# A change to a kernel

A Trainium2 kernel in raw Bass. Each change is traced through the code before it is run; then its result is given, and at the end why.

## The inputs

The reference program's inputs, by name, type and shape:

~~~text
x: float32 [1024, 512]
src: int32 [33792]
dst: int32 [33792]
edge_attr_128: float32 [33792, 128]
L0_gnn_weight: float32 [512, 512]
L0_gnn_bias: float32 [512]
L1_gnn_W1: float32 [512, 640]
L1_gnn_b1: float32 [512]
L1_gnn_W2: float32 [512, 512]
L1_gnn_b2: float32 [512]
L1_gnn_W_ih: float32 [1536, 512]
L1_gnn_W_hh: float32 [1536, 512]
L1_gnn_b_ih: float32 [1536]
L1_gnn_b_hh: float32 [1536]
L1_gnn_gamma: float32 [512]
L1_gnn_beta: float32 [512]
L1_gnn_run_mean: float32 [512]
L1_gnn_run_var: float32 [512]
L2_gnn_W: float32 [512, 1536]
L3_gnn_wc: float32 [512, 512]
L3_gnn_wn: float32 [512, 512]
L3_gnn_bias: float32 [512]
~~~

## The kernel

This version passes the check below. Parts that the changes do not touch are left out, as marked.

~~~python
from contextlib import ExitStack
import concourse.bass as bass
from concourse import mybir
ALU = mybir.AluOpType
ACT = mybir.ActivationFunctionType
F32 = mybir.dt.float32
F32R = mybir.dt.float32r
F16 = mybir.dt.float16
BF16 = mybir.dt.bfloat16
I32 = mybir.dt.int32
U16 = mybir.dt.uint16
AX_X = mybir.AxisListType.X
P = 128
KB = 256
EPS = 1e-5
FAR = 1.0e6
BIG = 1.0e30
TINY = 1.0e-30
def gnn_kernel(nc, x, x_t, src_t, dst_t, attr_t, w0, b0, w1h_t, w1e_t, b1, w2_t, b2, wih_t, whh_t,
               bih, bhh, gamma, beta, run_mean, run_var, wqkv, wc, wn, b3, out):
    N, D = x.shape
    EA, E = attr_t.shape
    NB = N // P
    KD = D // P
    SUPER = 2
    TILES = E // P
    SUPERS = TILES // SUPER
    RING = 4
    NV = -(-(SUPERS + NB - 1) // RING) * RING
    TURNS = NV // RING
    NT = NV * SUPER
    CLEARED = 4 ** RING
    H = 8
    DH = D // H
    assert EA == P and TILES * P == E and TILES % SUPER == 0 and SUPER == 2 and N == 2 * 512 and D == 512
    p_dram = nc.dram_tensor("messages_dram", [N, D], F32, kind="Internal").ap()
    qk_dram = nc.dram_tensor("queries_keys_dram", [4, D, N], F32, kind="Internal").ap()
    with ExitStack() as ctx:
        def sb(name, shape, dt):
            return ctx.enter_context(nc.sbuf_tensor(name, shape, dt))
        def sem(name):
            return ctx.enter_context(nc.semaphore(name))
        base = -(-nc.sbuf_base // 64) * 64
        arena = sb("arena", [P, 190 * KB], F32)
        def fast(name, kb, shape):
            return nc.alloc_sbuf_tensor_at(name, shape, F32R, offset=base + int(kb * 1024))
        def at(kb, size_kb):
            return arena[:, int(kb * KB):int((kb + size_kb) * KB)]
        def rows(kb, n, width):
            return at(kb, n * width / KB).rearrange("p (a b) -> p a b", a=n)
# ... lines 51 to 61 left out
        adj_r = fast("adj_r", 116, [P, NB, N])
# ... lines 63 to 65 left out
        oh_dst = at(180, 2).bitcast(BF16).rearrange("p (k t n) -> p k t n", k=2, t=4)
        iota_i = at(186, 4).bitcast(I32)
        edge_i = at(126, 3)[:, 0:2 * TILES].bitcast(I32).rearrange("p (a t) -> p a t", a=2)
        dst_f, src_f, plan_t = (at(kb, 2)[:, 0:NT].rearrange("p (v j) -> p v j", j=SUPER) for kb in (129, 131, 133))
        tile_f, is_k = at(135, 1)[:, 0:NV], at(136, 1)[:, 0:NV]
        w1h_s = rows(148, KD, D)
        p_s = rows(156, 4, D)
        w1e_s = at(186, 2)
        w2_s = rows(166, KD, D)
        agg = rows(92, NB, D)
        attr_s = rows(108, RING, SUPER * P)
# ... lines 77 to 112 left out
        ident = sb("ident", [P, P], F32)
        ones = sb("ones", [P, P], F32)
        node_h = sb("node_h", [P, N], F16)
        node_f = sb("node_f", [P, P], F32)
        visit_f = sb("visit_f", [P, NV], F32)
        dst_v = sb("dst_v", [P, NV, SUPER], F32)
        src_v = sb("src_v", [P, NV, SUPER], F32)
        src_i = sb("src_i", [P, NV, SUPER], I32)
        rel = sb("rel", [P, NV, SUPER], F32)
        blk = sb("blk", [P, NV], F32)
        end_f = sb("end_f", [P, NB], F32)
        end_i = sb("end_i", [P, NB], I32)
        turn_f = sb("turn_f", [P, TURNS], F32)
        turn_i = sb("turn_i", [P, TURNS], I32)
        last_i = sb("last_i", [P, NV], I32)
        ends_s = sb("ends_s", [P, 2, 2, 4], F32)
        zero_s = sb("zero_s", [P, 1], F32)
        ones_r = sb("ones_r", [P, 2], F32R)
        blk_i = sb("blk_i", [P, NV], I32)
        tile_i = sb("tile_i", [P, NV], I32)
        below = sb("below", [P, NB], F32)
        first_i = sb("first_i", [P, NB], I32)
        first_f = sb("first_f", [P, NB], F32)
        hits = sb("hits", [P, 1], F32)
        covered = sb("covered", [P, 1], F32)
        open_f = sb("open_f", [P, 1], F32)
        open_p = sb("open_p", [P, 1], F32)
        rounds_f = sb("rounds_f", [P, 1], F32)
        rounds_i = sb("rounds_i", [P, 1], I32)
        idx = sb("idx", [P, RING, SUPER], I32)
        eps_s = sb("eps_s", [P, 1], F32)
        dinv = sb("dinv", [P, NB], F32)
# ... lines 145 to 151 left out
        wide = sb("wide", [P, NB], F32)
        wide_n = sb("wide_n", [P, 1], F32)
        wide_i = sb("wide_i", [P, 1], I32)
        b2_row = sb("b2_row", [1, D], F32)
        b3_s = sb("b3_s", [P, D], F32)
        low = sb("low", [P, H * NB], F32)
        den = sb("den", [P, H * NB], F32)
        rden = sb("rden", [P, H * NB], F32)
        ps = ctx.enter_context(nc.psum_tensor("ps", [P, 8, 512], F32))
        ps_flat = ps[:, :, :].rearrange("p a n -> p (a n)")
        phase = sem("phase")
        s_edges, s_x, s_xt, s_w0, s_bias, s_w1h, s_w1e, s_w2 = (sem(f"loaded_{n}") for n in
            ("edges", "x", "xt", "w0", "bias", "w1h", "w1e", "w2"))
# ... lines 165 to 170 left out
        dve_step = sem("dve_step")
# ... lines 172 to 175 left out
        below_set, below_sum, hits_set, hits_sum = (sem(n) for n in ("below_set", "below_sum", "hits_set", "hits_sum"))
# ... lines 177 to 181 left out
        sup_mm, sup_out = sem("sup_mm"), sem("sup_out")
        seed_mm, onehot_set, count_mm, count_free, ct_set, tables_set, edge_tables_set = (sem(n) for n in
            ("seed_mm", "onehot_set", "count_mm", "count_free", "ct_set", "tables_set", "edge_tables_set"))
        adj_set, deg_mm, dinv_std, dinv_set, sup_scaled = (sem(n) for n in ("adj_set", "deg_mm", "dinv_std", "dinv_set", "sup_scaled"))
        sup_split = sem("sup_split")
        l0_mm, y_set, var_set, std_set, x_set = (sem(n) for n in ("l0_mm", "y_set", "var_set", "std_set", "x_set"))
        t_mm, t_out, p_mm, p_out = (sem(n) for n in ("t_mm", "t_out", "p_mm", "p_out"))
        attr_mm, pre_set, hi_set, lo_set, edge_hot, agg_mm, agg_free, agg_out = (sem(n) for n in
            ("attr_mm", "pre_set", "hi_set", "lo_set", "edge_hot", "agg_mm", "agg_free", "agg_out"))
        row_mm, row_out, mt_mm, mt_out, gate_mm, rz_pre, rz_set, n_pre, n_set, gate_free, bn_std = (sem(n) for n in
            ("row_mm", "row_out", "mt_mm", "mt_out", "gate_mm", "rz_pre", "rz_set", "n_pre", "n_set", "gate_free", "bn_std"))
# ... lines 193 to 204 left out
        def end_phase(eng, n):
            eng.drain().then_inc(phase, 1)
            eng.wait_ge(phase, 4 * n)
        def group(g):
            return g // (2 * KD), g % (2 * KD) // 2, g % 2
        def three_passes(pe, bank, k, a_hi, a_lo, b_hi, b_lo, start, stop):
            pe.matmul(bank, a_hi, b_hi, start=start, stop=False)
            pe.matmul(bank, a_hi, b_lo, start=False, stop=False)
            return pe.matmul(bank, a_lo, b_hi, start=False, stop=stop)
        def rounds(eng, body):
            eng.wait_ge(plan_set, 1)
            n = eng.value_load(rounds_i[0:1, 0:1], min_val=1, max_val=NB)
            with eng.Fori(0, NB) as r:
                with eng.If(r < n):
                    body(r)
        block = ctx.enter_context(nc.Block())
        @block.sync
        def _(sp):
            sp.dma_start(edge_i[:, 0, :], dst_t).then_inc(s_edges, 16)
            sp.dma_start(edge_i[:, 1, :], src_t).then_inc(s_edges, 16)
            sp.dma_start(w0_s, w0.rearrange("(k p) n -> p k n", p=P)).then_inc(s_w0, 16)
            sp.dma_start(xt, x_t.rearrange("(k p) n -> p k n", p=P)).then_inc(s_xt, 16)
            sp.dma_start(xn, x.rearrange("(b p) n -> p b n", p=P)).then_inc(s_x, 16)
            for dest, vec in ((b0_s, b0), (b1_s, b1), (brz_s, bih[0:2 * D]), (bhh_rz, bhh[0:2 * D]),
                              (bin_s, bih[2 * D:3 * D]), (bhn_s, bhh[2 * D:3 * D]), (bn_a, gamma),
                              (bn_b, beta), (mean_s, run_mean), (var_s, run_var), (b3_s[:], b3)):
                sp.dma_start(dest, vec.partition_broadcast(P)).then_inc(s_bias, 16)
            sp.dma_start(b2_row[:], b2.rearrange("(a n) -> a n", a=1)).then_inc(s_bias, 16)
            sp.dma_start(w1h_s, w1h_t.rearrange("(k p) n -> p k n", p=P)).then_inc(s_w1h, 16)
            sp.wait_ge(const_set, 7)
            sp.dma_start(w1e_s, w1e_t).then_inc(s_w1e, 16)
            for i in range(NB):
                sp.wait_ge(p_out, i + 1)
                sp.dma_start(p_dram[i * P:(i + 1) * P, :], p_s[:, i % 4, :]).then_inc(s_pw[i % 4], 16)
            sp.wait_ge(phase, 8)
            def edge_round(r):
                with sp.Fori(0, TURNS) as turn:
                    for u in range(RING):
                        v = turn * RING + u
                        first = sp.value_load(tile_i[0:1, bass.ds(v, 1)], min_val=0, max_val=SUPERS - 1)
                        sp.wait_ge(attr_mm, r * NT + v * SUPER + 2)
                        sp.dma_start(attr_s[:, u, :], attr_t[:, bass.ds(first * (SUPER * P), SUPER * P)])\
                          .then_inc(s_attr[u], 16)
# ... lines 248 to 285 left out
        def _(pool):
            pool.memset(ident[:], 0.0).then_inc(pool_step, 1)
            pool.iota(iota_i, pattern=[[1, N]], base=0, channel_multiplier=0).then_inc(pool_step, 1)
            pool.memset(ones[:], 1.0).then_inc(const_set, 1)
            pool.memset(eps_s[:], EPS).then_inc(const_set, 1)
            pool.memset(zero_s[:], 0.0).then_inc(const_set, 1)
# ... lines 292 to 294 left out
            pool.tensor_copy(node_f[:], iota_i[:, 0:P]).then_inc(const_set, 1)
            pool.tensor_copy(visit_f[:], iota_i[:, 0:NV]).then_inc(const_set, 1)
            pool.tensor_copy(node_h[:], iota_i).then_inc(const_set, 1)
            pool.wait_ge(s_x, 16)
            pool.wait_ge(s_bias, 12 * 16)
            for i in range(NB):
                pool.tensor_tensor(xn[:, i, :], xn[:, i, :], b0_s, ALU.add).then_inc(xb_set, 1)
            pool.tensor_tensor(brz_s, brz_s, bhh_rz, ALU.add).then_inc(xb_set, 1)
# ... lines 303 to 341 left out
            def split(whole, hi, lo, half_set, split_set):
                for k in range(KD):
                    pool.tensor_copy(hi[k][:], whole[:, k, :]).then_inc(half_set, 1)
                for k in range(KD):
                    pool.wait_ge(half_set, k + 1)
                    pool.tensor_tensor(lo[:, k, :], whole[:, k, :], hi[k][:].bitcast(F32), ALU.subtract)\
                        .then_inc(split_set, 1)
# ... lines 349 to 361 left out
        def _(act):
            def layer_std(n):
                act.wait_ge(var_set, n + 1)
                act.activation(std[:, n:n + 1], mv[:, n, 1:2], ACT.Sqrt, bias=eps_s[:, 0:1]).then_inc(std_set, 1)
            def turned(n, dest, bank):
                act.wait_ge(t_mm, n + 1)
                i = n % NB
                act.activation(dest[:, :, i * P:(i + 1) * P],
                               ps[:, bank, :].rearrange("p (k n) -> p k n", k=KD), ACT.Copy).then_inc(t_out, 1)
# ... lines 371 to 373 left out
            def place(b):
                return ps[:, 2 * (b % 4):2 * (b % 4) + 2, :].rearrange("p a n -> p (a n)")
            act.wait_ge(seed_mm, 1)
            for b in range(4):
                act.activation(place(b), zero_s[:, 0:1].broadcast_to([P, N]), ACT.Copy).then_inc(count_free, 1)
            act.wait_ge(plan_set, 1)
            for b in range(NB):
                end = act.value_load(end_i[0:1, b:b + 1], min_val=0, max_val=NB * NV)
                act.wait_ge(count_mm, end + RING)
                act.activation(ct[:, b, :], place(b), ACT.Copy, accum_out=indeg[:, b:b + 1]).then_inc(ct_set, 1)
                act.activation(adj_r[:, b, :], place(b), ACT.Sign).then_inc(adj_set, 1)
                if b < 4:
                    act.wait_ge(ct_set, b + 1)
                    act.wait_ge(adj_set, b + 1)
                    act.activation(place(b), zero_s[:, 0:1].broadcast_to([P, N]), ACT.Copy).then_inc(count_free, 1)
            end_phase(act, 1)
            act.wait_ge(deg_mm, 1)
            act.activation(dinv[:], ps[:, 7, 0:2 * NB].rearrange("p (i c) -> p i c", c=2)[:, :, 0], ACT.Sqrt)\
               .then_inc(dinv_std, 1)
            act.wait_ge(dinv_set, 1)
            for b in range(NB):
                act.activation(sup_hi[:, b, :], sup[:, b, :], ACT.Copy, scale=dinv[:, b:b + 1]).then_inc(sup_scaled, 1)
            for i in range(NB + 2):
                if i < NB:
# ... lines 398 to 402 left out
            for b in range(4):
                act.activation(ps[:, 4 + b, :], zero_s[:, 0:1].broadcast_to([P, D]), ACT.Copy).then_inc(agg_free, 1)
            def relu_round(r):
                def flush(v, b):
                    act.wait_ge(agg_mm, r * NT + v * SUPER + SUPER + 8)
                    act.sem_inc(act_round, 1)
                    bank = ps[:, bass.ds(b % 4 + 4, 1), :].rearrange("p a n -> p (a n)")
                    act.activation(arena[:, bass.ds(b * D + 92 * KB, D)], bank, ACT.Copy).then_inc(agg_out, 1)
                    act.wait_ge(agg_out, b + 1)
                    act.sem_inc(act_round, 1)
                    act.activation(bank, zero_s[:, 0:1].broadcast_to([P, D]), ACT.Copy).then_inc(agg_free, 1)
# ... lines 414 to 429 left out
            for b in range(NB):
                turned(NB + b, agg_t, b % 2)
            act.activation(var_s, var_s, ACT.Sqrt, bias=eps_s[:, 0:1]).then_inc(bn_std, 1)
            for c in range(2):
                act.wait_ge(row_mm, c + 1)
                act.activation(indeg_row[0:1, c * 512:(c + 1) * 512], ps[0:1, 2 + c, :], ACT.Copy).then_inc(row_out, 1)
            for g in range(2 * KD):
                act.wait_ge(mt_mm, g + 1)
# ... lines 438 to 469 left out
            def exps(u):
                act.wait_ge(s_low, u + 1)
                act.activation(logit[:, u % 2, :], logit[:, u % 2, :], ACT.Exp, bias=low[:, u:u + 1], scale=-1.0)\
                   .then_inc(s_exp, 1)
            def prob_out(u):
                for c in range(2):
                    act.wait_ge(s_tr, 2 * u + c + 1)
                    if u >= 2:
                        act.wait_ge(s_pv, u - 1)
                    act.activation(prob_t[:, u % 2, c * 512:(c + 1) * 512], ps[:, 4 + c, :], ACT.Copy)\
                       .then_inc(s_tout, 1)
            U = H * NB
# ... lines 482 to 500 left out
        def _(pe):
            def turn_block(n, source, bank, free=None):
                for k in range(KD):
                    mm = pe.transpose(ps[:, bank, k * P:(k + 1) * P], source[:, n % NB, k * P:(k + 1) * P], ident[:])
                mm.then_inc(t_mm, 1)
            pe.wait_ge(const_set, 7)
            pe.wait_ge(below_set, NB - 1)
            pe.matmul(ps[:, 6, 0:NB - 1], ones[:], below[:, 0:NB - 1], start=True, stop=True).then_inc(below_sum, 1)
            pe.wait_ge(s_w0, 16)
            pe.wait_ge(s_xt, 16)
            for i in range(NB):
                if i >= 4:
                    pe.wait_ge(sup_out, i - 3)
                for k in range(KD):
                    mm = pe.matmul(ps[:, i % 4, :], xt[:, k, i * P:(i + 1) * P], w0_s[:, k, :],
                                   start=(k == 0), stop=(k == KD - 1))
                mm.then_inc(sup_mm, 1)
            pe.wait_ge(hits_set, 1)
            pe.matmul(ps[:, 7, 0:1], ones[:], hits[:], start=True, stop=True).then_inc(hits_sum, 1)
            pe.sem_inc(count_mm, RING)
            pe.wait_ge(sup_out, NB)
            pe.wait_ge(hits_sum, 2)
            for bank in range(8):
                mm = pe.matmul(ps[:, bank, :], ident[:], w0_s[:, 0, :], start=True, stop=True)
# ... lines 525 to 544 left out
            rounds(pe, count_round)
            end_phase(pe, 1)
            pe.wait_ge(adj_set, 2 * NB)
            for i in range(NB):
                for b in range(NB):
                    mm = pe.matmul(ps[:, 7, 2 * i:2 * i + 2], adj_r[:, b, i * P:(i + 1) * P], ones_r[:],
                                   start=(b == 0), stop=(b == NB - 1))
            pe.wait_ge(wide_set, 1)
            pe.matmul(ps[:, 7, 2 * NB:2 * NB + 1], ones[:], wide_n[:], start=True, stop=True).then_inc(deg_mm, 1)
            pe.wait_ge(s_w1h, 16)
            for i in range(NB + 4):
                if i < NB:
# ... lines 557 to 580 left out
            end_phase(pe, 2)
            pe.sem_inc(attr_mm, 8)
            pe.sem_inc(agg_mm, 8)
            pe.wait_ge(s_w1e, 16)
            for bank in range(4, 8):
                mm = pe.matmul(ps[:, bank, :], ident[:], xt[:, 0, 0:512], start=True, stop=True)
            mm.then_inc(seed_mm, 1)
            def edge_round(r):
                def attr_products(turn, n):
                    t = r * NT + turn * (RING * SUPER) + n
                    slot = n // SUPER % RING
                    if n % SUPER == 0:
                        pe.wait_ge(s_attr[slot], (r * TURNS + turn + n // (RING * SUPER)) * 16 + 16)
                    pe.wait_ge(pre_set, t + 5)
                    pe.matmul(ps[:, n % 4, :], attr_s[:, slot, (n % SUPER) * P:(n % SUPER + 1) * P], w1e_s,
                              start=True, stop=True).then_inc(attr_mm, 1)
                def body(turn, last):
                    for n in range(RING * SUPER):
# ... lines 599 to 624 left out
            for b in range(NB):
                mm = pe.transpose(ps[0:1, 2 + b // 4, (b % 4) * P:(b % 4 + 1) * P], indeg[:, b:b + 1], ident[:])
                if b % 4 == 3:
                    mm.then_inc(row_mm, 1)
            pe.wait_ge(s_w2, 16)
            pe.wait_ge(s_bias, 12 * 16)
            pe.wait_ge(t_out, 2 * NB)
            for g in range(2 * KD):
                c, m = g // KD, g % KD
                if g >= 4:
                    pe.wait_ge(mt_out, g - 3)
                for k in range(KD):
                    pe.matmul(ps[:, 4 + g % 4, :], w2_s[:, k, m * P:(m + 1) * P], agg_t[:, k, c * 512:(c + 1) * 512],
                              start=(k == 0), stop=False)
                pe.wait_ge(row_out, c + 1)
                pe.matmul(ps[:, 4 + g % 4, :], b2_row[0:1, m * P:(m + 1) * P], indeg_row[0:1, c * 512:(c + 1) * 512],
                          start=False, stop=True).then_inc(mt_mm, 1)
            pe.wait_ge(s_whh, 16)
            pe.wait_ge(s_wih, 32)
# ... lines 644 to 699 left out
            def scores(u):
                h, i = u // NB, u % NB
                if u >= 2:
                    pe.wait_ge(s_low, u - 1)
                if i == 0:
                    pe.wait_ge(s_head[h % 2], 64 * (h // 2 + 1))
                for c in range(2):
                    for a in range(2):
                        mm = pe.matmul(ps[:, 2 * (u % 2) + c, :], q_h[h % 2][:, i * P:(i + 1) * P],
                                       k_h[h % 2][:, a, c * 512:(c + 1) * 512], start=(a == 0), stop=(a == 1))
                mm.then_inc(s_mm, 1)
            def turn_probs(u):
                pe.wait_ge(s_prob, u + 1)
                for b in range(NB):
                    if b % 4 == 0 and u >= 1:
                        pe.wait_ge(s_tout, 2 * u - 1 + b // 4)
                    mm = pe.transpose(ps[:, 4 + b // 4, (b % 4) * P:(b % 4 + 1) * P],
                                      prob[:, u % 2, b * P:(b + 1) * P], ident[:])
                    if b % 4 == 3:
                        mm.then_inc(s_tr, 1)
            def weigh(u):
                h, i = u // NB, u % NB
                if i == 0 and h >= 2:
                    pe.wait_ge(s_att, h - 1)
                for b in range(NB):
                    if b % 4 == 0:
                        pe.wait_ge(s_tout, 2 * u + 1 + b // 4)
                    mm = pe.matmul(ps[:, 6 + h % 2, i * DH:(i + 1) * DH], prob_t[:, u % 2, b * P:(b + 1) * P],
                                   v_s[:, b, h * DH:(h + 1) * DH], start=(b == 0), stop=(b == NB - 1))
                mm.then_inc(s_pv, 1)
            U = H * NB
# ... lines 731 to 778 left out
        def _(dve):
            done = [0]
            def link(ins):
                done[0] += 1
                ins.then_inc(dve_step, 1)
                dve.wait_ge(dve_step, done[0])
            def norm_stats(n):
                link(dve.bn_stats(stats[:, n, :], y_s[:, n % 2, :]))
                dve.bn_aggr(mv[:, n, :], stats[:, n, :]).then_inc(var_set, 1)
            def norm_apply(n):
                dve.wait_ge(std_set, n + 1)
                link(dve.reciprocal(rstd[:, n:n + 1], std[:, n:n + 1]))
                dve.tensor_scalar(xn[:, n % NB, :], y_s[:, n % 2, :], mv[:, n, 0:1], rstd[:, n:n + 1],
                                  ALU.subtract, ALU.mult).then_inc(x_set, 1)
            flat = lambda t: t[:, :, :].rearrange("p v j -> p (v j)")
            dve.memset(flat(dst_f)[:, TILES:NT], FAR)
            dve.memset(flat(src_f)[:, TILES:NT], 0.0)
            dve.wait_ge(s_edges, 32)
            link(dve.tensor_copy(flat(dst_f)[:, 0:TILES], edge_i[:, 0, :]))
            link(dve.tensor_copy(flat(src_f)[:, 0:TILES], edge_i[:, 1, :]))
            for b in range(1, NB):
                dve.tensor_scalar(flat(rel), flat(dst_f), float(b * P), 0.0, ALU.is_lt, ALU.add,
                                  accum_out=below[:, b - 1:b]).then_inc(below_set, 1)
                dve.wait_ge(below_set, b)
            dve.wait_ge(below_sum, 1)
            link(dve.tensor_copy(first_i[:, 0:NB - 1], ps[:, 6, 0:NB - 1]))
            link(dve.tensor_scalar(first_i[:, 0:NB - 1], first_i[:, 0:NB - 1], (SUPER * P).bit_length() - 1, None,
                                   ALU.logical_shift_right))
            link(dve.tensor_copy(first_f[:, 0:NB - 1], first_i[:, 0:NB - 1]))
            dve.wait_ge(const_set, 7)
            for b in range(1, NB):
                link(dve.tensor_scalar(first_f[:, b - 1:b], first_f[:, b - 1:b], float(SUPERS - 1), float(b),
                                       ALU.min, ALU.add))
            link(dve.tensor_scalar(blk[:], visit_f[:], first_f[:, 0:1], None, ALU.is_ge))
            for b in range(2, NB):
                link(dve.scalar_tensor_tensor(blk[:], visit_f[:], first_f[:, b - 1:b], blk[:], ALU.is_ge, ALU.add))
            link(dve.memset(dst_v[:], 0.0))
            link(dve.memset(src_v[:], 0.0))
            for b in range(NB):
                link(dve.tensor_scalar(is_k, blk[:], float(b), None, ALU.is_equal))
                mask = is_k[:, b:NV].unsqueeze(2).broadcast_to([P, NV - b, SUPER])
                for a_f, a_v in ((dst_f, dst_v), (src_f, src_v)):
                    link(dve.tensor_tensor(plan_t[:, b:NV, :], a_f[:, 0:NV - b, :], mask, ALU.mult))
                    link(dve.tensor_tensor(a_v[:, b:NV, :], a_v[:, b:NV, :], plan_t[:, b:NV, :], ALU.add))
            blk_b = blk[:].unsqueeze(2).broadcast_to([P, NV, SUPER])
            link(dve.scalar_tensor_tensor(rel[:], blk_b, -float(P), dst_v[:], ALU.mult, ALU.add))
            link(dve.tensor_scalar(flat(plan_t), flat(rel), 0.0, None, ALU.is_ge))
            dve.scalar_tensor_tensor(flat(plan_t), flat(rel), float(P), flat(plan_t), ALU.is_lt, ALU.mult,
                                     accum_out=hits[:]).then_inc(hits_set, 1)
            dve.wait_ge(hits_sum, 1)
            link(dve.tensor_scalar(covered[:], ps[:, 7, 0:1], float(E), None, ALU.is_equal))
            link(dve.tensor_scalar(open_f[:], covered[:], -1.0, 1.0, ALU.mult, ALU.add))
            link(dve.tensor_scalar(open_p[:], open_f[:], -float(P), None, ALU.mult))
            link(dve.tensor_scalar(rounds_f[:], open_f[:], float(NB - 1), 1.0, ALU.mult, ALU.add))
            link(dve.tensor_copy(rounds_i[:], rounds_f[:]))
            for a_f, a_v in ((dst_f, dst_v), (src_f, src_v)):
                link(dve.tensor_scalar(flat(a_v), flat(a_v), covered[:, 0:1], None, ALU.mult))
                link(dve.scalar_tensor_tensor(flat(a_v), flat(a_f), open_f[:, 0:1], flat(a_v), ALU.mult, ALU.add))
            link(dve.tensor_scalar(end_f[:, 0:NB - 1], first_f[:, 0:NB - 1], covered[:, 0:1], None, ALU.mult))
            link(dve.tensor_scalar(end_f[:, NB - 1:NB], covered[:], float(NV), None, ALU.mult))
            for b in range(NB):
                link(dve.scalar_tensor_tensor(end_f[:, b:b + 1], open_f[:], float((b + 1) * NV), end_f[:, b:b + 1],
                                              ALU.mult, ALU.add))
            link(dve.tensor_copy(end_i[:], end_f[:]))
            link(dve.tensor_scalar(blk[:], blk[:], covered[:, 0:1], None, ALU.mult))
            link(dve.memset(is_k[:, 0:2], 0.0))
            link(dve.tensor_tensor(is_k[:, 2:NV], blk[:, 1:NV - 1], blk[:, 0:NV - 2], ALU.subtract))
            link(dve.tensor_scalar(tile_f, blk[:], 1.0, None, ALU.add))
            link(dve.tensor_tensor(is_k[:, 2:NV], is_k[:, 2:NV], tile_f[:, 0:NV - 2], ALU.mult))
            link(dve.tensor_copy(last_i[:], is_k))
            link(dve.tensor_copy(blk_i[:], blk[:]))
            by_turn = lambda t: t[:, 0:NV].rearrange("p (n u) -> p n u", u=RING)
            link(dve.tensor_scalar(tile_f, blk[:], 4.0, -4.0, ALU.is_ge, ALU.mult))
            link(dve.tensor_tensor(tile_f, tile_f, blk[:], ALU.add))
# ... lines 853 to 855 left out
                                              ALU.mult, ALU.add))
            link(dve.tensor_copy(turn_i[:], turn_f[:]))
            link(dve.tensor_copy(ones_r[:], ones[:, 0:2]))
            link(dve.tensor_tensor(tile_f, visit_f[:], blk[:], ALU.subtract))
            link(dve.tensor_scalar(tile_f, tile_f, float(SUPERS - 1), None, ALU.min))
            link(dve.tensor_copy(tile_i[:], tile_f))
            link(dve.tensor_copy(src_i[:], src_v[:]))
            def start_tables():
                link(dve.scalar_tensor_tensor(rel[:], blk_b, -float(P), dst_v[:], ALU.mult, ALU.add))
            def next_tables(tables_set, steps):
                dve.tensor_scalar(rel[:], rel[:], open_p[:, 0:1], None, ALU.add).then_inc(tables_set, 1)
                dve.wait_ge(tables_set, steps + 2)
                dve.sem_inc(rounds_done, 1)
# ... lines 869 to 872 left out
            def count_round(r):
                with dve.Fori(0, TURNS) as turn:
                    for n in range(RING):
# ... lines 876 to 878 left out
                        for j in range(SUPER):
# ... lines 880 to 883 left out
                            ins = dve.tensor_scalar(oh_src[:, n, j, :], node_h[:], ends_s[:, n // 2, 1, t:t + 1], None,
                                                    ALU.is_equal)
                        ins.then_inc(onehot_set, 1)
                dve.wait_ge(dst_hot, r * NV + NV)
                dve.wait_ge(onehot_set, r * NV + NV)
# ... lines 889 to 891 left out
            for b in range(NB):
                diag = adj_r[:, b, b * P:(b + 1) * P]
                dve.tensor_tensor(diag, diag.bitcast(F32), ident[:], ALU.add).then_inc(adj_set, 1)
            dve.tensor_scalar(wide[:], indeg[:], 4096.0, 0.0, ALU.is_gt, ALU.add, accum_out=wide_n[:]).then_inc(wide_set, 1)
            dve.wait_ge(dinv_std, 1)
            dve.reciprocal(dinv[:], dinv[:]).then_inc(dinv_set, 1)
            dve.tensor_copy(wide_i[:], ps[:, 7, 2 * NB:2 * NB + 1])
            dve.wait_ge(dinv_set, 1)
            for b in range(NB):
                dve.wait_ge(sup_scaled, b + 1)
                dve.scalar_tensor_tensor(sup_lo[:, b, :], sup[:, b, :], dinv[:, b:b + 1], sup_hi[:, b, :].bitcast(F32),
                                         ALU.mult, ALU.subtract).then_inc(sup_split, 1)
            dve.wait_ge(xb_set, NB + 1)
            def messages(n):
                dve.wait_ge(p_mm, n + 1)
                if n >= 4:
                    dve.wait_ge(s_pw[n % 4], 16)
                dve.tensor_tensor(p_s[:, n % 4, :], ps[:, 6 + n % 2, :], b1_s, ALU.add).then_inc(p_out, 1)
# ... lines 910 to 927 left out
                def one_hots(turn, k):
                    t = r * NT + turn * (RING * SUPER) + 4 * k
                    dve.wait_ge(agg_mm, t + 4)
                    where = rel[:, bass.ds(turn * RING + k * (4 // SUPER), 4 // SUPER), :]
                    dve.tensor_tensor(oh_edge[:, k % 2, :, :], node_f[:].unsqueeze(1).broadcast_to([P, 4, P]),
                                      where.rearrange("p v j -> p (v j)").unsqueeze(2).broadcast_to([P, 4, P]),
                                      ALU.is_equal).then_inc(edge_hot, 1)
                def add(turn, n):
                    t = r * NT + turn * (RING * SUPER) + n
                    w = n // SUPER
                    dve.wait_ge(attr_mm, t + 9)
                    if n % SUPER == 0:
                        dve.wait_ge(s_gath[w % RING], (r * TURNS + turn + w // RING) * 32 + 32)
                    dve.tensor_tensor(msg[:, n % 4, :], ps[:, n % 4, :], gath[:, w % RING, n % SUPER, :], ALU.add)\
                       .then_inc(pre_set, 1)
                def low_part(turn, n):
                    t = r * NT + turn * (RING * SUPER) + n
                    dve.wait_ge(hi_set, t + 1)
                    dve.scalar_tensor_tensor(msg_lo[:, n % 4, :], msg[:, n % 4, :], 0.0, msg_hi[:, n % 4, :].bitcast(F32),
                                             ALU.max, ALU.subtract).then_inc(lo_set, 1)
                def body(turn, last):
                    for n in range(RING * SUPER):
                        if n % 4 == 0:
                            one_hots(turn, n // 4)
                        if n + 1 < RING * SUPER or not last:
                            add(turn, n + 1)
                        low_part(turn, n)
# ... lines 955 to 991 left out
            def turned_low(n, x_hi, x_lo, x_out):
                dve.wait_ge(t_out, n + 1)
                i = n % NB
                c = slice(i * P, (i + 1) * P)
                dve.tensor_tensor(x_lo[:, :, c], ps[:, i % 2, :].rearrange("p (k n) -> p k n", k=KD),
                                  x_hi[:, :, c].bitcast(F32), ALU.subtract).then_inc(x_out, 1)
# ... lines 998 to 1013 left out
            def lowest(u):
                dve.wait_ge(s_mm, u + 1)
                if u >= 2:
                    dve.wait_ge(s_prob, u - 1)
                dve.tensor_tensor_reduce(out=logit[:, u % 2, :],
                                         in0=ps[:, 2 * (u % 2):2 * (u % 2) + 2, :].rearrange("p a n -> p (a n)"),
                                         in1=no_edge[:, u % NB, :], scale=1.0, scalar=3.0e38, op0=ALU.add,
                                         op1=ALU.min, accum_out=low[:, u:u + 1]).then_inc(s_low, 1)
            def probs(u):
                dve.wait_ge(s_exp, u + 1)
                if u >= 2:
                    dve.wait_ge(s_tr, 2 * u - 2)
                dve.scalar_tensor_tensor(prob[:, u % 2, :], logit[:, u % 2, :], 1.0, cnt_n[:, u % NB, :], ALU.mult,
                                         ALU.mult, accum_out=den[:, u:u + 1]).then_inc(s_prob, 1)
            def head_out(h):
                dve.wait_ge(s_pv, NB * (h + 1))
                c = slice(h * NB, (h + 1) * NB)
                link(dve.tensor_scalar(rden[:, c], den[:, c], TINY, None, ALU.max))
                link(dve.reciprocal(rden[:, c], rden[:, c]))
                dve.tensor_tensor(att[:, :, h * DH:(h + 1) * DH], ps[:, 6 + h % 2, :].rearrange("p (i f) -> p i f", i=NB),
                                  rden[:, c].unsqueeze(2).broadcast_to([P, NB, DH]), ALU.mult).then_inc(s_att, 1)
            U = H * NB
# ... lines 1036 to 1078 left out
def build(nc, aps, out):
    gnn_kernel(nc, *aps, out)
def kernel(**inputs):
# ... lines 1082 to 1085 left out
    def a(name):
        return _np.asarray(inputs[name])
    def c(v):
        return _np.ascontiguousarray(v)
# ... lines 1090 to 1120 left out
    for name, value in laid.items():
        arrays[f"in_{name}_dram"] = value
        aps.append(nc.dram_tensor(f"in_{name}_dram", value.shape, _mybir.dt.from_np(value.dtype),
                                  kind="ExternalInput").ap())
    out = nc.dram_tensor("out_0_dram", x.shape, _mybir.dt.float32, kind="ExternalOutput").ap()
# ... lines 1126 to 1129 left out
~~~

## The check

Each version is built for the chip and then run in the instruction-level simulator with its race detector on. The run must end, and the outputs must be finite and agree with the reference within bounds. A version can fail by a data race, a semaphore race, a deadlock, NaN or inf, wrong values, a read of memory that it has not written, or a refusal by the build. The simulator fills memory that was never written with NaN and refuses most reads of bytes that still belong to an earlier tile. The race detector takes semaphore waits and drains, with what follows from them, as order. Queue order serves between TensorE's matmuls and transposes, except in the row-tile case below; on another engine it does not order a compute instruction's write after an earlier compute instruction's read, whatever the distance. It also counts as data races, when nothing orders them, two engines on one PSUM bank and 32-partition quadrant, reads included; two matmuls from different row tiles of one tiling mode into one bank and quadrant; and two Pool instructions in which different Q7 cores both read or both write the same 16 partitions, the cores being counted from each operand's start partition. A wait on an engine's compute instruction covers its earlier compute instructions. Most reads of SBUF or PSUM bytes last written under another tensor's name are refused, padding included.

## Change 1, to the kernel above

~~~diff
--- before.py
+++ after.py
@@ -13,7 +13,7 @@
 P = 128
 KB = 256
 EPS = 1e-5
-FAR = 1.0e6
+FAR = 30000.0
 BIG = 1.0e30
 TINY = 1.0e-30
 def gnn_kernel(nc, x, x_t, src_t, dst_t, attr_t, w0, b0, w1h_t, w1e_t, b1, w2_t, b2, wih_t, whh_t,
@@ -66,11 +66,15 @@
         oh_dst = at(180, 2).bitcast(BF16).rearrange("p (k t n) -> p k t n", k=2, t=4)
         iota_i = at(186, 4).bitcast(I32)
         edge_i = at(126, 3)[:, 0:2 * TILES].bitcast(I32).rearrange("p (a t) -> p a t", a=2)
-        dst_f, src_f, plan_t = (at(kb, 2)[:, 0:NT].rearrange("p (v j) -> p v j", j=SUPER) for kb in (129, 131, 133))
+        ends_f, ends_v, plan_h = (at(kb, 2).bitcast(F16).rearrange("p (a t) -> p a t", a=2)[:, :, 0:NT]
+                                  .rearrange("p a (v j) -> p a v j", j=SUPER) for kb in (129, 131, 133))
         tile_f, is_k = at(135, 1)[:, 0:NV], at(136, 1)[:, 0:NV]
+        mask_h, plan_t = at(137, 1).bitcast(F16)[:, 0:NV], at(138, 2)[:, 0:NT].rearrange("p (v j) -> p v j", j=SUPER)
+        step_f = at(184, 1)[:, 0:NV]
+        deg_row = at(180, 4)[0:1, :]
         w1h_s = rows(148, KD, D)
         p_s = rows(156, 4, D)
-        w1e_s = at(186, 2)
+        w1e_s, b2_row = at(186, 2), at(188, 2)[0:1, :]
         w2_s = rows(166, KD, D)
         agg = rows(92, NB, D)
         attr_s = rows(108, RING, SUPER * P)
@@ -115,8 +119,8 @@
         node_h = sb("node_h", [P, N], F16)
         node_f = sb("node_f", [P, P], F32)
         visit_f = sb("visit_f", [P, NV], F32)
-        dst_v = sb("dst_v", [P, NV, SUPER], F32)
-        src_v = sb("src_v", [P, NV, SUPER], F32)
+        both_v = sb("both_v", [P, 2, NV, SUPER], F32)
+        dst_v, src_v = both_v[:, 0, :, :], both_v[:, 1, :, :]
         src_i = sb("src_i", [P, NV, SUPER], I32)
         rel = sb("rel", [P, NV, SUPER], F32)
         blk = sb("blk", [P, NV], F32)
@@ -152,7 +156,6 @@
         wide = sb("wide", [P, NB], F32)
         wide_n = sb("wide_n", [P, 1], F32)
         wide_i = sb("wide_i", [P, 1], I32)
-        b2_row = sb("b2_row", [1, D], F32)
         b3_s = sb("b3_s", [P, D], F32)
         low = sb("low", [P, H * NB], F32)
         den = sb("den", [P, H * NB], F32)
@@ -182,7 +185,7 @@
         sup_mm, sup_out = sem("sup_mm"), sem("sup_out")
         seed_mm, onehot_set, count_mm, count_free, ct_set, tables_set, edge_tables_set = (sem(n) for n in
             ("seed_mm", "onehot_set", "count_mm", "count_free", "ct_set", "tables_set", "edge_tables_set"))
-        adj_set, deg_mm, dinv_std, dinv_set, sup_scaled = (sem(n) for n in ("adj_set", "deg_mm", "dinv_std", "dinv_set", "sup_scaled"))
+        adj_set, deg_mm, dinv_set, sup_scaled = (sem(n) for n in ("adj_set", "deg_mm", "dinv_set", "sup_scaled"))
         sup_split = sem("sup_split")
         l0_mm, y_set, var_set, std_set, x_set = (sem(n) for n in ("l0_mm", "y_set", "var_set", "std_set", "x_set"))
         t_mm, t_out, p_mm, p_out = (sem(n) for n in ("t_mm", "t_out", "p_mm", "p_out"))
@@ -229,10 +232,10 @@
                               (bin_s, bih[2 * D:3 * D]), (bhn_s, bhh[2 * D:3 * D]), (bn_a, gamma),
                               (bn_b, beta), (mean_s, run_mean), (var_s, run_var), (b3_s[:], b3)):
                 sp.dma_start(dest, vec.partition_broadcast(P)).then_inc(s_bias, 16)
-            sp.dma_start(b2_row[:], b2.rearrange("(a n) -> a n", a=1)).then_inc(s_bias, 16)
             sp.dma_start(w1h_s, w1h_t.rearrange("(k p) n -> p k n", p=P)).then_inc(s_w1h, 16)
             sp.wait_ge(const_set, 7)
             sp.dma_start(w1e_s, w1e_t).then_inc(s_w1e, 16)
+            sp.dma_start(b2_row, b2.rearrange("(a n) -> a n", a=1)).then_inc(s_w1e, 16)
             for i in range(NB):
                 sp.wait_ge(p_out, i + 1)
                 sp.dma_start(p_dram[i * P:(i + 1) * P, :], p_s[:, i % 4, :]).then_inc(s_pw[i % 4], 16)
@@ -296,7 +299,7 @@
             pool.tensor_copy(visit_f[:], iota_i[:, 0:NV]).then_inc(const_set, 1)
             pool.tensor_copy(node_h[:], iota_i).then_inc(const_set, 1)
             pool.wait_ge(s_x, 16)
-            pool.wait_ge(s_bias, 12 * 16)
+            pool.wait_ge(s_bias, 11 * 16)
             for i in range(NB):
                 pool.tensor_tensor(xn[:, i, :], xn[:, i, :], b0_s, ALU.add).then_inc(xb_set, 1)
             pool.tensor_tensor(brz_s, brz_s, bhh_rz, ALU.add).then_inc(xb_set, 1)
@@ -387,9 +390,9 @@
                     act.wait_ge(adj_set, b + 1)
                     act.activation(place(b), zero_s[:, 0:1].broadcast_to([P, N]), ACT.Copy).then_inc(count_free, 1)
             end_phase(act, 1)
-            act.wait_ge(deg_mm, 1)
-            act.activation(dinv[:], ps[:, 7, 0:2 * NB].rearrange("p (i c) -> p i c", c=2)[:, :, 0], ACT.Sqrt)\
-               .then_inc(dinv_std, 1)
+            for c in range(2):
+                act.wait_ge(row_mm, c + 1)
+                act.activation(deg_row[0:1, c * 512:(c + 1) * 512], ps[0:1, 4 + c, :], ACT.Sqrt).then_inc(row_out, 1)
             act.wait_ge(dinv_set, 1)
             for b in range(NB):
                 act.activation(sup_hi[:, b, :], sup[:, b, :], ACT.Copy, scale=dinv[:, b:b + 1]).then_inc(sup_scaled, 1)
@@ -431,7 +434,7 @@
                 turned(NB + b, agg_t, b % 2)
             act.activation(var_s, var_s, ACT.Sqrt, bias=eps_s[:, 0:1]).then_inc(bn_std, 1)
             for c in range(2):
-                act.wait_ge(row_mm, c + 1)
+                act.wait_ge(row_mm, c + 3)
                 act.activation(indeg_row[0:1, c * 512:(c + 1) * 512], ps[0:1, 2 + c, :], ACT.Copy).then_inc(row_out, 1)
             for g in range(2 * KD):
                 act.wait_ge(mt_mm, g + 1)
@@ -511,12 +514,13 @@
             for i in range(NB):
                 if i >= 4:
                     pe.wait_ge(sup_out, i - 3)
+                if i == 3:
+                    pe.wait_ge(hits_set, 1)
+                    pe.matmul(ps[:, 7, 0:1], ones[:], hits[:], start=True, stop=True).then_inc(hits_sum, 1)
                 for k in range(KD):
                     mm = pe.matmul(ps[:, i % 4, :], xt[:, k, i * P:(i + 1) * P], w0_s[:, k, :],
                                    start=(k == 0), stop=(k == KD - 1))
                 mm.then_inc(sup_mm, 1)
-            pe.wait_ge(hits_set, 1)
-            pe.matmul(ps[:, 7, 0:1], ones[:], hits[:], start=True, stop=True).then_inc(hits_sum, 1)
             pe.sem_inc(count_mm, RING)
             pe.wait_ge(sup_out, NB)
             pe.wait_ge(hits_sum, 2)
@@ -545,12 +549,17 @@
             rounds(pe, count_round)
             end_phase(pe, 1)
             pe.wait_ge(adj_set, 2 * NB)
-            for i in range(NB):
+            for c in range(2):
                 for b in range(NB):
-                    mm = pe.matmul(ps[:, 7, 2 * i:2 * i + 2], adj_r[:, b, i * P:(i + 1) * P], ones_r[:],
+                    mm = pe.matmul(ps[0:2, 4 + c, :], ones_r[:], adj_r[:, b, c * 512:(c + 1) * 512],
                                    start=(b == 0), stop=(b == NB - 1))
+                mm.then_inc(row_mm, 1)
+            for i in range(NB):
+                if i % 4 == 0:
+                    pe.wait_ge(row_out, i // 4 + 1)
+                pe.transpose(ps[:, 7, i:i + 1], deg_row[0:1, i * P:(i + 1) * P], ident[0:1, 0:1])
             pe.wait_ge(wide_set, 1)
-            pe.matmul(ps[:, 7, 2 * NB:2 * NB + 1], ones[:], wide_n[:], start=True, stop=True).then_inc(deg_mm, 1)
+            pe.matmul(ps[:, 7, NB:NB + 1], ones[:], wide_n[:], start=True, stop=True).then_inc(deg_mm, 1)
             pe.wait_ge(s_w1h, 16)
             for i in range(NB + 4):
                 if i < NB:
@@ -581,7 +590,7 @@
             end_phase(pe, 2)
             pe.sem_inc(attr_mm, 8)
             pe.sem_inc(agg_mm, 8)
-            pe.wait_ge(s_w1e, 16)
+            pe.wait_ge(s_w1e, 32)
             for bank in range(4, 8):
                 mm = pe.matmul(ps[:, bank, :], ident[:], xt[:, 0, 0:512], start=True, stop=True)
             mm.then_inc(seed_mm, 1)
@@ -627,7 +636,6 @@
                 if b % 4 == 3:
                     mm.then_inc(row_mm, 1)
             pe.wait_ge(s_w2, 16)
-            pe.wait_ge(s_bias, 12 * 16)
             pe.wait_ge(t_out, 2 * NB)
             for g in range(2 * KD):
                 c, m = g // KD, g % KD
@@ -636,7 +644,7 @@
                 for k in range(KD):
                     pe.matmul(ps[:, 4 + g % 4, :], w2_s[:, k, m * P:(m + 1) * P], agg_t[:, k, c * 512:(c + 1) * 512],
                               start=(k == 0), stop=False)
-                pe.wait_ge(row_out, c + 1)
+                pe.wait_ge(row_out, c + 3)
                 pe.matmul(ps[:, 4 + g % 4, :], b2_row[0:1, m * P:(m + 1) * P], indeg_row[0:1, c * 512:(c + 1) * 512],
                           start=False, stop=True).then_inc(mt_mm, 1)
             pe.wait_ge(s_whh, 16)
@@ -791,62 +799,70 @@
                 dve.tensor_scalar(xn[:, n % NB, :], y_s[:, n % 2, :], mv[:, n, 0:1], rstd[:, n:n + 1],
                                   ALU.subtract, ALU.mult).then_inc(x_set, 1)
             flat = lambda t: t[:, :, :].rearrange("p v j -> p (v j)")
-            dve.memset(flat(dst_f)[:, TILES:NT], FAR)
-            dve.memset(flat(src_f)[:, TILES:NT], 0.0)
+            dve.memset(flat(ends_f[:, 0])[:, TILES:NT], FAR)
+            dve.memset(flat(ends_f[:, 1])[:, TILES:NT], 0.0)
             dve.wait_ge(s_edges, 32)
-            link(dve.tensor_copy(flat(dst_f)[:, 0:TILES], edge_i[:, 0, :]))
-            link(dve.tensor_copy(flat(src_f)[:, 0:TILES], edge_i[:, 1, :]))
+            for a in range(2):
+                ins = dve.tensor_copy(flat(ends_f[:, a])[:, 0:TILES], edge_i[:, a, :])
+            link(ins)
             for b in range(1, NB):
-                dve.tensor_scalar(flat(rel), flat(dst_f), float(b * P), 0.0, ALU.is_lt, ALU.add,
+                dve.tensor_scalar(flat(plan_h[:, b % 2]), flat(ends_f[:, 0]), float(b * P), 0.0, ALU.is_lt, ALU.add,
                                   accum_out=below[:, b - 1:b]).then_inc(below_set, 1)
-                dve.wait_ge(below_set, b)
             dve.wait_ge(below_sum, 1)
             link(dve.tensor_copy(first_i[:, 0:NB - 1], ps[:, 6, 0:NB - 1]))
             link(dve.tensor_scalar(first_i[:, 0:NB - 1], first_i[:, 0:NB - 1], (SUPER * P).bit_length() - 1, None,
                                    ALU.logical_shift_right))
             link(dve.tensor_copy(first_f[:, 0:NB - 1], first_i[:, 0:NB - 1]))
             dve.wait_ge(const_set, 7)
-            for b in range(1, NB):
-                link(dve.tensor_scalar(first_f[:, b - 1:b], first_f[:, b - 1:b], float(SUPERS - 1), float(b),
-                                       ALU.min, ALU.add))
+            link(dve.scalar_tensor_tensor(first_f[:, 0:NB - 1], first_f[:, 0:NB - 1], float(SUPERS - 1), visit_f[:, 1:NB],
+                                          ALU.min, ALU.add))
             link(dve.tensor_scalar(blk[:], visit_f[:], first_f[:, 0:1], None, ALU.is_ge))
             for b in range(2, NB):
                 link(dve.scalar_tensor_tensor(blk[:], visit_f[:], first_f[:, b - 1:b], blk[:], ALU.is_ge, ALU.add))
-            link(dve.memset(dst_v[:], 0.0))
-            link(dve.memset(src_v[:], 0.0))
+            dve.memset(ends_v[:, :, 0:NB, :], 0.0)
             for b in range(NB):
-                link(dve.tensor_scalar(is_k, blk[:], float(b), None, ALU.is_equal))
-                mask = is_k[:, b:NV].unsqueeze(2).broadcast_to([P, NV - b, SUPER])
-                for a_f, a_v in ((dst_f, dst_v), (src_f, src_v)):
-                    link(dve.tensor_tensor(plan_t[:, b:NV, :], a_f[:, 0:NV - b, :], mask, ALU.mult))
-                    link(dve.tensor_tensor(a_v[:, b:NV, :], a_v[:, b:NV, :], plan_t[:, b:NV, :], ALU.add))
+                link(dve.tensor_scalar(mask_h, blk[:], float(b), None, ALU.is_equal))
+                mask = mask_h[:, b:NV].unsqueeze(2).broadcast_to([P, NV - b, SUPER])
+                whose = plan_h if b else ends_v
+                for a in range(2):
+                    ins = dve.tensor_tensor(whose[:, a, b:NV, :], ends_f[:, a, 0:NV - b, :], mask, ALU.mult)
+                link(ins)
+                if b:
+                    for a in range(2):
+                        ins = dve.tensor_tensor(ends_v[:, a, b:NV, :], ends_v[:, a, b:NV, :], plan_h[:, a, b:NV, :], ALU.add)
+                    link(ins)
             blk_b = blk[:].unsqueeze(2).broadcast_to([P, NV, SUPER])
-            link(dve.scalar_tensor_tensor(rel[:], blk_b, -float(P), dst_v[:], ALU.mult, ALU.add))
+            link(dve.scalar_tensor_tensor(rel[:], blk_b, -float(P), ends_v[:, 0], ALU.mult, ALU.add))
             link(dve.tensor_scalar(flat(plan_t), flat(rel), 0.0, None, ALU.is_ge))
             dve.scalar_tensor_tensor(flat(plan_t), flat(rel), float(P), flat(plan_t), ALU.is_lt, ALU.mult,
                                      accum_out=hits[:]).then_inc(hits_set, 1)
             dve.wait_ge(hits_sum, 1)
             link(dve.tensor_scalar(covered[:], ps[:, 7, 0:1], float(E), None, ALU.is_equal))
             link(dve.tensor_scalar(open_f[:], covered[:], -1.0, 1.0, ALU.mult, ALU.add))
-            link(dve.tensor_scalar(open_p[:], open_f[:], -float(P), None, ALU.mult))
+            dve.tensor_scalar(open_p[:], open_f[:], -float(P), None, ALU.mult)
             link(dve.tensor_scalar(rounds_f[:], open_f[:], float(NB - 1), 1.0, ALU.mult, ALU.add))
-            link(dve.tensor_copy(rounds_i[:], rounds_f[:]))
-            for a_f, a_v in ((dst_f, dst_v), (src_f, src_v)):
-                link(dve.tensor_scalar(flat(a_v), flat(a_v), covered[:, 0:1], None, ALU.mult))
-                link(dve.scalar_tensor_tensor(flat(a_v), flat(a_f), open_f[:, 0:1], flat(a_v), ALU.mult, ALU.add))
+            dve.tensor_copy(rounds_i[:], rounds_f[:])
+            for a in range(2):
+                ins = dve.tensor_scalar(flat(ends_v[:, a]), flat(ends_v[:, a]), covered[:, 0:1], None, ALU.mult)
+            link(ins)
+            for a in range(2):
+                dve.scalar_tensor_tensor(both_v[:, a, :, :], ends_f[:, a], open_f[:, 0:1], ends_v[:, a], ALU.mult, ALU.add)
             link(dve.tensor_scalar(end_f[:, 0:NB - 1], first_f[:, 0:NB - 1], covered[:, 0:1], None, ALU.mult))
-            link(dve.tensor_scalar(end_f[:, NB - 1:NB], covered[:], float(NV), None, ALU.mult))
-            for b in range(NB):
-                link(dve.scalar_tensor_tensor(end_f[:, b:b + 1], open_f[:], float((b + 1) * NV), end_f[:, b:b + 1],
-                                              ALU.mult, ALU.add))
-            link(dve.tensor_copy(end_i[:], end_f[:]))
+            dve.tensor_scalar(end_f[:, NB - 1:NB], covered[:], float(NV), None, ALU.mult)
+            link(dve.tensor_scalar(first_f[:], visit_f[:, 1:NB + 1], open_f[:, 0:1], float(NV), ALU.mult, ALU.mult))
+            link(dve.tensor_tensor(end_f[:], end_f[:], first_f[:], ALU.add))
+            dve.tensor_copy(end_i[:], end_f[:])
             link(dve.tensor_scalar(blk[:], blk[:], covered[:, 0:1], None, ALU.mult))
-            link(dve.memset(is_k[:, 0:2], 0.0))
-            link(dve.tensor_tensor(is_k[:, 2:NV], blk[:, 1:NV - 1], blk[:, 0:NV - 2], ALU.subtract))
-            link(dve.tensor_scalar(tile_f, blk[:], 1.0, None, ALU.add))
-            link(dve.tensor_tensor(is_k[:, 2:NV], is_k[:, 2:NV], tile_f[:, 0:NV - 2], ALU.mult))
-            link(dve.tensor_copy(last_i[:], is_k))
-            link(dve.tensor_copy(blk_i[:], blk[:]))
+            def edge_tables():
+                link(dve.memset(step_f[:, 0:2], 0.0))
+                link(dve.tensor_tensor(step_f[:, 2:NV], blk[:, 1:NV - 1], blk[:, 0:NV - 2], ALU.subtract))
+                link(dve.scalar_tensor_tensor(step_f[:, 2:NV], blk[:, 0:NV - 2], 1.0, step_f[:, 2:NV], ALU.add, ALU.mult))
+                link(dve.tensor_copy(last_i[:], step_f))
+                link(dve.tensor_copy(blk_i[:], blk[:]))
+                link(dve.tensor_tensor(step_f, visit_f[:], blk[:], ALU.subtract))
+                link(dve.tensor_scalar(step_f, step_f, float(SUPERS - 1), None, ALU.min))
+                link(dve.tensor_copy(tile_i[:], step_f))
+                link(dve.tensor_copy(src_i[:], src_v))
             by_turn = lambda t: t[:, 0:NV].rearrange("p (n u) -> p n u", u=RING)
             link(dve.tensor_scalar(tile_f, blk[:], 4.0, -4.0, ALU.is_ge, ALU.mult))
             link(dve.tensor_tensor(tile_f, tile_f, blk[:], ALU.add))
@@ -856,12 +872,8 @@
                                               ALU.mult, ALU.add))
             link(dve.tensor_copy(turn_i[:], turn_f[:]))
             link(dve.tensor_copy(ones_r[:], ones[:, 0:2]))
-            link(dve.tensor_tensor(tile_f, visit_f[:], blk[:], ALU.subtract))
-            link(dve.tensor_scalar(tile_f, tile_f, float(SUPERS - 1), None, ALU.min))
-            link(dve.tensor_copy(tile_i[:], tile_f))
-            link(dve.tensor_copy(src_i[:], src_v[:]))
             def start_tables():
-                link(dve.scalar_tensor_tensor(rel[:], blk_b, -float(P), dst_v[:], ALU.mult, ALU.add))
+                link(dve.scalar_tensor_tensor(rel[:], blk_b, -float(P), dst_v, ALU.mult, ALU.add))
             def next_tables(tables_set, steps):
                 dve.tensor_scalar(rel[:], rel[:], open_p[:, 0:1], None, ALU.add).then_inc(tables_set, 1)
                 dve.wait_ge(tables_set, steps + 2)
@@ -893,10 +905,11 @@
                 diag = adj_r[:, b, b * P:(b + 1) * P]
                 dve.tensor_tensor(diag, diag.bitcast(F32), ident[:], ALU.add).then_inc(adj_set, 1)
             dve.tensor_scalar(wide[:], indeg[:], 4096.0, 0.0, ALU.is_gt, ALU.add, accum_out=wide_n[:]).then_inc(wide_set, 1)
-            dve.wait_ge(dinv_std, 1)
-            dve.reciprocal(dinv[:], dinv[:]).then_inc(dinv_set, 1)
-            dve.tensor_copy(wide_i[:], ps[:, 7, 2 * NB:2 * NB + 1])
+            dve.wait_ge(deg_mm, 1)
+            dve.reciprocal(dinv[:], ps[:, 7, 0:NB]).then_inc(dinv_set, 1)
+            dve.tensor_copy(wide_i[:], ps[:, 7, NB:NB + 1])
             dve.wait_ge(dinv_set, 1)
+            edge_tables()
             for b in range(NB):
                 dve.wait_ge(sup_scaled, b + 1)
                 dve.scalar_tensor_tensor(sup_lo[:, b, :], sup[:, b, :], dinv[:, b:b + 1], sup_hi[:, b, :].bitcast(F32),
~~~

### Trace

1. The diff, in order.
 - `FAR` becomes 30000.0.
 - `ends_f`, `ends_v`, `plan_h` are fp16 views of the arena at 129, 131, 133. `mask_h` is at 137, `plan_t` at 138, `step_f` at 184, `deg_row` at 180 to 184, `b2_row` at 188 to 190.
 - `both_v` holds `dst_v` and `src_v`. The tensor `b2_row` and the semaphore `dinv_std` go.
 - The `b2_row` DMA moves from `s_bias` (12 to 11 transfers) to `s_w1e` (1 to 2).
 - Degrees: a row in banks 4 and 5, a Sqrt on ScalarE, eight transposes into bank 7, a reciprocal on VectorE. `row_mm` and `row_out` gain two counts, and later waits become `c + 3`.
 - The `hits` product moves to `i == 3`.
 - The DVE plan is rewritten with fewer links. `edge_tables()` runs after `dinv_set`.

2. Is fp16 exact here? Node ids are below 1024, under fp16's 2048 integer limit. 30000 = 16 × 1875, and fp16 spacing there is 16, so the marker is exact. A mask of 0 or 1 keeps products exact, and each visit has one `blk`, so sums add one nonzero term. `rel` for padding is at least 30000 − 7·128 = 29104, and in open rounds it loses at most 8·128 more, so it never lands in 0..127. Values close.

3. Shapes. `at(129, 2)` is 512 floats or 1024 halves, 512 per `a`; the old view needed `NT <= 512` as well. The views 129-131, 131-133, 133-135, 135, 136, 137, 138-140 are disjoint. `b2_row` has 2·256 = 512 columns = D, and `deg_row` has 1024 = N. `step_f` holds NV, at most 256.

4. Initial bytes. `ends_f` columns 0 to TILES come from copies and the rest from memsets; the link after the second copy covers all four. For b = 0, `whose` is `ends_v` and the product writes `0:NV` for both `a`, so the small memset is redundant. Later adds read written bytes. For b = 1 and b = 7 the source is `0:NV - b` and the target `b:NV`, the same shift as before.

5. Does a lost link leave a write after a read? `mask_h` is rewritten after `link(ins)` on the products. `plan_h` is rewritten after `link(ins)` on the adds. The memset of `ends_v` is followed by the linked mask before its overwrite. `open_p` is covered by the link on `rounds_f`, `rounds_i` by the `ends_v` link, and both `both_v` writes by the link on `end_f`. `end_f[:, NB - 1:NB]` is covered by the link on `first_f`, before the add. `end_i` is covered by the link on `blk`. These close.

6. The `below` loop lost `dve.wait_ge(below_set, b)`. Trips b = 1, 3, 5, 7 write `plan_h[:, 1]` and 2, 4, 6 write `plan_h[:, 0]`. Nobody reads this scratch, so there is no write after read, only a write after a write with a full instruction between. The Trainium skill, on VectorE DRAIN, reports one intervening DVE op removing the measured same-engine staleness; that measurement is of read after write, not of this pair. The check's stated refusal names write after earlier read. A remaining risk. The accumulators go to separate fp32 columns, and PE waits for `NB - 1` = 7. The next `plan_h` write follows `below_sum`, behind all seven.

7. Arithmetic of the short forms. `first_f` takes min 127-like `SUPERS - 1`, then adds `visit_f[:, 1:NB]` = 1..7, matching `float(b)`. The later `first_f` is (1..8)·open·NV, matching `(b + 1) * NV`. It overwrites `first_f` after the linked `end_f` read. `visit_f` is ready by `const_set` 7.

8. `hits` at `i == 3`: can it deadlock? DVE needs `below_sum`, issued before the loop, and `const_set`; it waits on no `sup_mm` in the printed lines before `hits_set`. Bank 7 is apart from banks 0 to 3 and from bank 6. PE's `hits_sum` wait for 2 is unchanged; the second increment is left out.

9. `b2_row` at 188 overlays `iota_i` (186 to 190). SP issues it after `const_set` 7, behind the last copy `node_h`. Both transfers on `s_w1e` are waited in full at 32, so no partial count is accepted. PE waits there before the biased product. Bias order for others: Pool's wait of 11·16 equals the eleven listed transfers and feeds `xb_set`. The removed PE wait covered only `b2_row` for the operands that follow it in print. Users of 188 to 190 in lines left out cannot be seen.

10. Degrees. The stationary `ones_r` is [P, 2] and the moving operand 512 float32r columns, so the output is `ps[0:2, 4 + c, :]`, one full bank. Each column sums all eight `b`, as before. ACT's reads of banks 4 and 5 ended before phase 1; `adj_set` 16 covers the diagonals. ACT waits `row_mm` 1 while PE may write bank 5: different banks. PE waits `row_out` 1 at i = 0 and 2 at i = 4.

11. The transposes: [1, 128] against `ident[0:1, 0:1]` gives [128, 1] fp32 at column i of bank 7. Each clears only bits, as the Trainium skill's PSUM page says of `first_mm`, so finished columns keep data. `wide` then writes column 8 with `start=True`, and `deg_mm` rises last. DVE reads columns 0 to 7 and column 8 after it. 1/sqrt(deg) is unchanged in meaning.

12. Cycle? PE needs `wide_set`; DVE raises it before waiting `deg_mm`. ACT needs `row_mm`, PE needs `adj_set`, DVE's diagonal adds need neither. `dinv_set` releases ACT's `sup_hi`. None closes a cycle. The later `messages` use of bank 7 depends on DVE work behind these reads.

13. Counters. `row_mm` reaches 2, then 3 and 4; ACT waits `c + 3`, and `row_out` likewise. No printed wait keeps the old number.

14. `deg_row` covers `oh_dst`, whose PE reads ended before phase 1, and both are arena bytes. `adj_r` (116 to 148) overwrites the plan area, so does `edge_tables` read there? It reads `blk`, `visit_f`, `src_v` and `step_f`, all outside 116 to 148; `step_f` writes 0:2 and 2:NV first. That was why `is_k` had to be replaced. `(blk + 1) * step` matches the old pair. SP reads `tile_i` after phase 8, later than the DVE work. Whether `count_round` uses `blk_i` or `last_i` is left out, as is the owner of byte range 184.

15. Weighing: no certain fault in the printed lines. The riskiest accesses are the alternating scratch writes of step 6, closed for reads by `pe.wait_ge(below_set, NB - 1)`, and `edge_tables` after `adj_r`, closed by `step_f = at(184, 1)[:, 0:NV]`. A pass is expected, a data race being the next most likely result.

Verdict before the run: it passes the check (chance of passing: 75 in 100).

### Result

The version failed with a data race.

~~~text
RaceCondition: Single-core race (core 0)
WRITE(arena) without proper synchronization with prior op WRITE(arena) which is DVE instruction #5, but this WRITE is only synchronized with DVE instructions through #4.
Prior Instruction I-5901 : DVE TensorScalarPtr wait:S[dve_step]>=1 out=[dt.float16@arena_set+68608:[[97280, 128], [1, 280]], dt.float32@below_set:[[8, 128], [1, 1]]] in=[dt.float16@arena_set+66048:[[97280, 128], [1, 280]], 128, 0] op0=AluOpType.is_lt reverse0=False op1=AluOpType.add reverse1=False apply_transpose=False is_tensor_scalar_addr=False is_scalar_tensor_tensor=False is_tensor_tensor_scan=False negate_second_output=False  update:S[below_set]++1
Current Instruction I-5903 : DVE TensorScalarPtr out=[dt.float16@arena_set+68608:[[97280, 128], [1, 280]], dt.float32@below_set+2:[[8, 128], [1, 1]]] in=[dt.float16@arena_set+66048:[[97280, 128], [1, 280]], 384, 0] op0=AluOpType.is_lt reverse0=False op1=AluOpType.add reverse1=False apply_transpose=False is_tensor_scalar_addr=False is_scalar_tensor_tensor=False is_tensor_tensor_scan=False negate_second_output=False  update:S[below_set]++1
~~~

## Trying a fix

The message sets the write of I-5901 to `arena_set+68608` against I-5903's write to the same bytes. Their immediates are 128 and 384, so they are trips b = 1 and b = 3 of the `below` loop, both writing `plan_h[:, 1]`. I-5901 is DVE instruction #5, and I-5903 is ordered only behind #4. The change removed `dve.wait_ge(below_set, b)`; alternating two halves puts one instruction between the writes but no completion wait. Pairs 2/4, 3/5, 4/6 and 5/7 have the same slip. Step 6 saw the pair but left it as a risk. A repair that keeps the two halves must make trip b wait for trip b - 2. A wait for b - 2 counts does that inside the loop, leaves neighbouring trips free and keeps the two halves useful.

~~~diff
--- before.py
+++ after.py
@@ -807,4 +807,6 @@
             link(ins)
             for b in range(1, NB):
+                if b > 2:
+                    dve.wait_ge(below_set, b - 2)
                 dve.tensor_scalar(flat(plan_h[:, b % 2]), flat(ends_f[:, 0]), float(b * P), 0.0, ALU.is_lt, ALU.add,
                                   accum_out=below[:, b - 1:b]).then_inc(below_set, 1)
~~~

Trips 3 to 7 wait for counts 1 to 5, each raised by the last writer of the same half, so every reuse is ordered. All awaited increments come earlier in the DVE queue, so no deadlock arises; `split` waits on `half_set` in the same way. The final count stays 7. The remaining risk is a second fault that the early stop hid, chiefly in `step_f` at 184, `b2_row` at 188 or the moved tables, whose neighbours are left out. Chance of passing: 77 in 100.

The patched version passed the check.

The run confirms the cause, since the patch adds only these waits; the patched version was not run on a chip. The waits cure the race without extra order. As nobody reads the scratch, they change no value: what they supply is the order between the writes that the check asks for. They give up overlap at distance two only: trip b may still overlap trip b - 1. No printed line shows another place to mend. The forecast's "whose neighbours are left out" is too wide: `oh_dst = at(180, 2)` and `w1e_s, b2_row = at(186, 2), at(188, 2)[0:1, :]` print three owners there.

## Why change 1 failed

The check takes waits and drains, with what follows from them, as order, and between compute instructions lets queue order serve only for TensorE's matmuls and transposes, except in the row-tile case. On VectorE two writes to the same bytes therefore need a wait or a drain between them, even if nobody reads them. Before the change `dve.wait_ge(below_set, b)` ordered each overwrite of `rel`.

On a chip no value depends on this pair: the scratch is never read, and later `plan_h` writes follow `below_sum`, which PE raises after all seven trips.

The trace in hindsight. Step 6 went wrong. It found the exact pair, "Trips b = 1, 3, 5, 7 write `plan_h[:, 1]`", then set it aside because the scratch is unread and because the check names write after read in words. It left "A remaining risk", although the check's general rule, order from waits and drains, covers two writes as well. The DRAIN measurement it cited concerns, as the step itself said, reads after writes, and grants nothing to this pair.

Step 15 repeats the error by finding no certain fault and calling the place "closed for reads" by `pe.wait_ge(below_set, NB - 1)`, which leaves the writes open. That wait holds PE and does not order one DVE trip after another.

Step 7's "127-like `SUPERS - 1`" has no basis. The printed count of 280 gives NT = 280 and NV = 140, hence SUPERS from 130 to 133. The slip does no harm.

To carry over. When a per-trip wait on an engine other than TensorE is dropped and a scratch output alternates between two buffers, check that a wait or a drain still orders trip b after trip b − 2, even if nobody reads the scratch, because the race detector counts write after write.
